# A change to a kernel

A Trainium2 kernel in raw Bass. Each change is traced through the code before it is run; then its result is given, and at the end why.

## The inputs

From the reference program:

~~~python
kernel_name = 'mk_xattn_seq_d2_seqx_r4_e37ab4'
~~~

The reference program's inputs, by name, type and shape:

~~~text
x: float32 [32, 128, 512]
ctx_2048: float32 [32, 128, 512]
mask_Bx1xSxS2_ff0: float32 [32, 1, 128, 128]
L0_xattn_w_qk: float32 [128, 128]
L0_xattn_w_v: float32 [128, 128]
L0_xattn_b_v: float32 [128]
L0_xattn_w_t: float32 [128, 128]
L0_xattn_b_t: float32 [128]
L1_xattn_Wq: float32 [512, 512]
L1_xattn_bq: float32 [512]
L1_xattn_Wk: float32 [512, 128]
L1_xattn_bk: float32 [128]
L1_xattn_Wv: float32 [512, 128]
L1_xattn_bv: float32 [128]
L1_xattn_Wo: float32 [512, 512]
L1_xattn_bo: float32 [512]
L1_xattn_gamma: float32 [512]
L1_xattn_beta: float32 [512]
~~~

## The kernel

This version passes the check below. Parts that the changes do not touch are left out, as marked.

~~~python
from contextlib import ExitStack
import numpy as np
import concourse.bass as bass
from concourse import mybir
F32 = mybir.dt.float32
F32R = mybir.dt.float32r
I32 = mybir.dt.int32
ALU = mybir.AluOpType
ACT = mybir.ActivationFunctionType
AX = mybir.AxisListType
P = 128
B = 32
PAIRS = B // 2
N = 512
KC = N // P
KV = 8
G = 4
HD = 16
SCALE = 0.25
COL_EPS = 1e-7
LN_EPS = 1e-6
# ... lines 22 to 25 left out
BW = P + 2
# ... lines 27 to 46 left out
WIDE_USES = (
# ... lines 48 to 50 left out
    ("tva12", 1), ("tva13", 1), ("mx20", 2), ("mx21", 2), ("mx22", 2), ("mx23", 2), ("mx30", 2), ("mx31", 2),
    ("mx32", 2), ("mx33", 2), ("wo1", 3), ("et0", 1), ("et1", 1), ("en11", 1), ("en12", 1), ("z0", 0),
    ("en13", 1), ("m", 2), ("b00", 1), ("b01", 1), ("st00", 2), ("st01", 2), ("st02", 2), ("st03", 2),
    ("st04", 2), ("k", 1), ("st05", 2), ("st06", 2), ("st07", 2), ("z1", 0), ("r0", 2), ("o00", 2), ("o01", 2),
    ("st10", 2), ("st11", 2), ("st12", 2), ("st13", 2), ("v", 1), ("st14", 2), ("st15", 2), ("b10", 1),
    ("b11", 1), ("st16", 2), ("r1", 2), ("st17", 2), ("o10", 2), ("o11", 2), ("vt", 1),
)
# ... lines 58 to 69 stand in the diff
    at, held = past
    held = {bank: (name, back + 1) for bank, (name, back) in held.items()}
    plan = {}
    for name, stage in uses:
        if stage in stages:
            bank = first + at
            plan[name] = (bank, *held.get(bank, (None, 0)))
            held[bank] = (name, 0)
            at = (at + 1) % slots
    return plan, (at, held)
def build_xattn(nc, x, ctx, mask, w_qk, w_v, w_t, b_t, Wq, Wk, Wv, Wo, bo, gamma, beta, columns, consts, out):
    es = ExitStack()
    with es:
        def sb(name, shape, dt=F32):
            return es.enter_context(nc.sbuf_tensor(name, shape, dt))
        def ps(name, shape):
            return es.enter_context(nc.psum_tensor(name, shape, F32))
# ... lines 87 to 103 left out
        att = sb("att", [P, 2, KC, N])
        setup = att[:].rearrange("p a b n -> p (a b n)")
# ... lines 106 to 113 left out
        wo_h = sb("wo_h", [P, G, N], F32R)
        wo_l = sb("wo_l", [P, G, N], F32R)
        bq_s = sb("bq_s", [P, G])
        bo_b = sb("bo_b", [P, N])
        gamma_b = sb("gamma_b", [P, N])
        beta_b = sb("beta_b", [P, N])
# ... lines 120 to 155 left out
        prob = sb("prob", [P, KV, G * P])
        sides = sb("sides", [P, 2, G * P])
        dens = sb("dens", [P, G * P])
        stage_o = prob[:, 0:G]
        stage_kv = x2[:].rearrange("p a j l -> p (a j l)").rearrange("p (w k c) -> p w k c", w=2, k=KC)
        all_masks = prob[:].rearrange("p k n -> p (k n)")
        res, outb = late[:, 0], late[:, 1]
# ... lines 163 to 168 stand in the diff
        yi = sb("yi", [P, 2], I32)
        banks = ps("banks", [P, GEN_SLOTS + WIDE_SLOTS, N])
        SEMS = dict(
            cw_copied=1, xh_done=2, x_split=2, yh_done=2, y_split=2, kb_done=1, kp_done=1, ta_done=4, tv_done=2, xrb_done=2, gam_done=2, out_ready=2, ln_var=6, ln_step=13,
            z_ps=2, tva_ps=8, et_ps=2, k_ps=1, v_ps=1, vt_ps=1, en_ps=8, b_ps=4,
            q_ps=4, r_ps=2, mx_ps=16, m_ps=1, st_ps=16, o_ps=4, wo_ps=2,
# ... lines 175 to 178 left out
            at_done=2, atl_done=2, res_done=2, bns_done=2, ln_sums=1, ln_guess=1,
        )
        sem = {k: es.enter_context(nc.semaphore(k)) for k in SEMS}
# ... lines 182 to 184 left out
        qstack_in = [es.enter_context(nc.semaphore(f"qstack_in{p}")) for p in range(KV // 2)]
        maxrow_in = es.enter_context(nc.semaphore("maxrow_in"))
        qstack_zeros = es.enter_context(nc.semaphore("qstack_zeros"))
        dens_in = es.enter_context(nc.semaphore("dens_in"))
        values_in = es.enter_context(nc.semaphore("values_in"))
        kstack_in = es.enter_context(nc.semaphore("kstack_in"))
        out_sem = [es.enter_context(nc.semaphore(f"out_done{j}")) for j in range(2)]
# ... lines 192 to 214 left out
        wo_high = es.enter_context(nc.semaphore("wo_high"))
        wo_ready = es.enter_context(nc.semaphore("wo_ready"))
# ... lines 217 to 225 stand in the diff
                return
            eng.wait_ge(sem[name], value)
        RELEASE = {}
        for j in range(2):
            RELEASE[f"z{j}"] = ("zl_done", j, 0)
            RELEASE[f"et{j}"] = ("etl_done", j, 1)
            RELEASE[f"r{j}"] = ("xr_done", j, 2)
# ... lines 233 to 255 left out
        def slot(plan, name):
            return plan[name][0]
        def wait_slot(eng, plan, name, i, have=None):
            _, prev, back = plan[name]
            if prev is not None:
                signal, n, stage = RELEASE[prev]
                if have is not None and have[0] == signal:
                    if (1 - back - stage) * SEMS[signal] + n <= have[1] * SEMS[signal] + have[2]:
                        return
                wait(eng, signal, i - back + 1 - stage, n)
# ... lines 266 to 272 left out
        LAST, past = plans((2, 3), past, LAST_GEN_USES, LAST_WIDE_USES)
        END, past = plans((3,), past, LAST_GEN_USES, LAST_WIDE_USES)
        block = es.enter_context(nc.Block())
        @block.sync
        def _(sp):
            def load_x(pair):
                sp.dma_start(xs[:], x[bass.ts(pair, 2)].rearrange("b c n -> c b n")).then_inc(x_in, 16)
            def load_y(pair):
                sp.dma_start(ys[:], ctx[bass.ts(pair, 2)].rearrange("b c n -> c b n")).then_inc(y_in, 16)
# ... lines 282 to 289 stand in the diff
                             outb[:, j:j + 1, :]).then_inc(out_sem[j], 16)
            def stack_q(q):
                if isinstance(q, int) and q == 0:
                    sp.wait_ge(qstack_zeros, 1)
                wait(sp, "qh_done", q, G - 1)
                wait(sp, "st_ps", q - 1, 15)
                for p in range(KV // 2):
# ... lines 297 to 299 left out
                wait(sp, "ql_done", q, G - 1)
# ... lines 301 to 303 left out
            def stack_maxima(q):
                wait(sp, "mrep_done", q, 0)
                sp.dma_start(qstack[96:P:MROW_STEP].rearrange("r p j g l -> r (p j g) l").bitcast(F32),
                             mrep[:].bitcast(F32)).then_inc(maxrow_in, 16)
            def gather_denominators(q, j):
                wait(sp, "side_done", q, 2 * j + 1)
                for odd in range(2):
                    sp.dma_start(dens[odd:P:2], sides[1 - odd:P:2, odd]).then_inc(dens_in, 16)
            def gather_values(q, j):
                sp.wait_ge(dens_in, (2 * q + j + 1) * 32)
                sp.dma_start(sides[1:P:2, 0], sides[1:P:2, 1]).then_inc(values_in, 16)
            def stack_k(i):
# ... lines 316 to 318 left out
                for p in range(KV // 2):
                    rows, heads = slice(32 * p, 32 * p + 32), slice(2 * p, 2 * p + 2)
# ... lines 321 to 369 left out
            def first_iteration(i, load_next, s1, s2, s3, setup=False):
                if s1:
                    next_mask(i)
                if load_next:
                    next_x(i)
                    next_y(i)
                if setup:
                    load_late_weights()
# ... lines 378 to 395 stand in the diff
            sp.dma_start(stage_kv[:, 0], Wk.rearrange("(k p) n -> p k n", p=P)).then_inc(wkv_in, 16)
            sp.dma_start(stage_kv[:, 1], Wv.rearrange("(k p) n -> p k n", p=P)).then_inc(wkv_in, 16)
            sp.dma_start(all_masks, mask.rearrange("b o l s -> (b o l s)").rearrange("(p f) -> p f", p=P)
                         ).then_inc(allmask_in, 16)
            first_iteration(0, True, True, False, False, setup=True)
            iteration(1, True, True, True, False)
            iteration(2, True, True, True, True)
# ... lines 403 to 410 stand in the diff
        def _(pool):
            one_col = one.broadcast_to([P, N])
# ... lines 413 to 417 left out
            def split_x(i, j):
# ... lines 419 to 421 left out
                nc.gpsimd.tensor_tensor(xh[:, j], xs[:, j], one_col, ALU.mult).then_inc(sem["xh_done"], 1)
# ... lines 423 to 444 left out
            def add_bias(i, j, h):
                wait(pool, "ta_raw", i, 4 * j + 2 * h + 1)
                part = ta[:, j, 2 * h:2 * h + 2, 0:X0]
                nc.gpsimd.tensor_tensor(part, part, cb_s[:].unsqueeze(1).broadcast_to([P, 2, X0]), ALU.add
                                        ).then_inc(sem["ta_done"], 1)
            def scale_values(i, j):
                wait(pool, "rowinv_done", i, j)
                wait(pool, "ta_done", i, 2 * j + 1)
                part = ta[:, j, :, 0:BW]
                nc.gpsimd.tensor_tensor(part, part, rowinv[:, j].unsqueeze(2).broadcast_to([P, KC, BW]), ALU.mult
# ... lines 455 to 461 stand in the diff
                wait(pool, "gam_done", q, j)
                nc.gpsimd.tensor_tensor(outb[:, j], outb[:, j], beta_b[:], ALU.add).then_inc(sem["out_ready"], 1)
            def variance(q):
                step = [0]
                def link(ins):
                    ins.then_inc(sem["ln_var"], 1)
                    wait(pool, "ln_var", q, step[0])
                    step[0] += 1
                op = nc.gpsimd.tensor_tensor
                v, t, dev = nv[:, 0], nv[:, 4], nv[:, 5]
                wait(pool, "bns_done", q, 1)
                wait(pool, "nrm_done", q - 1, 1)
# ... lines 474 to 482 left out
            def newton_root(q):
                step = [0]
                def link(ins):
                    ins.then_inc(sem["ln_step"], 1)
                    wait(pool, "ln_step", q, step[0])
                    step[0] += 1
                op = nc.gpsimd.tensor_tensor
                half, t, dev, shift = nv[:, 1], nv[:, 4], nv[:, 5], nv[:, 7]
# ... lines 491 to 496 left out
                op(shift, shift, nv[:, 6], ALU.mult).then_inc(sem["ln_step"], 1)
            def x2_low(i, j):
                wait(pool, "x2h_done", i, j)
                wait(pool, "v_ps", i, 0)
                nc.gpsimd.tensor_tensor(x2l[:, :, j], x2[:, :, j], x2h[:, :, j].bitcast(F32), ALU.subtract).then_inc(sem["x2l_done"], 1)
            def at_low(q, j):
                wait(pool, "ath_done", q, j)
                wait(pool, "wo_ps", q, j - 1)
                nc.gpsimd.tensor_tensor(atl[:], at[:].rearrange("p (g l) -> p g l", g=G), ath[:].bitcast(F32), ALU.subtract
                   ).then_inc(sem["atl_done"], 1)
# ... lines 507 to 546 left out
            def first_iteration(i, s1, s2, s3, split_next, setup=False):
# ... lines 548 to 565 left out
                if setup:
                    out_weights_low()
# ... lines 568 to 589 stand in the diff
            wait(pool, "yh_done", 0, 0)
            nc.gpsimd.tensor_tensor(yh[:, 1], ys[:, 1], one_col, ALU.mult).then_inc(sem["yh_done"], 1)
            wait(pool, "yh_done", 0, 1)
            wait(pool, "y_split", 0, 0)
            nc.gpsimd.tensor_tensor(yl[:, 1], ys[:, 1], yh[:, 1].bitcast(F32), ALU.subtract).then_inc(sem["y_split"], 1)
            pool.wait_ge(wt_copied, 1)
            nc.gpsimd.tensor_copy(cw_s[:, A0:X0], wtT_s).then_inc(cw_sides, 1)
            first_iteration(0, True, False, False, True, setup=True)
            pool.wait_ge(rows_in, 16 * 3)
            iteration(1, True, True, False, True)
            iteration(2, True, True, True, True)
# ... lines 601 to 608 stand in the diff
            pe.wait_ge(wqk_in, 16)
            mm(banks[:, GRAM_BANK, 0:P], wqk_s, wqk_s, start=True, stop=True).then_inc(gram_ps, 1)
# ... lines 611 to 613 left out
            def z_project(i, plan, j):
# ... lines 615 to 621 left out
                mm(o, gram_l[:], xh[:, j], start=False, stop=True).then_inc(sem["z_ps"], 1)
# ... lines 623 to 643 left out
            def attend(i, plan, j, h):
# ... lines 645 to 648 left out
                for half in range(2):
                    m = 2 * h + half
                    o = banks[:, slot(plan, name), half * 256:half * 256 + BW]
                    for n in range(KC):
                        last = mm(o, att[:, j, n, bass.ts(m, P)], ta[:, j, n, 0:BW], start=n == 0, stop=n == KC - 1)
                last.then_inc(sem["b_ps"], 1)
            def ctx_transpose(i, plan, j):
# ... lines 656 to 659 left out
                for k in range(KC):
                    last = nc.tensor.transpose(banks[:, slot(plan, name), bass.ts(k, P)], ys[:, j, bass.ts(k, P)], ident)
# ... lines 662 to 679 left out
            def q_project(q, plan, i, g):
                name = f"q{g}"
                if g == 0:
                    wait(pe, "x2l_done", q, 1)
                wait_slot(pe, plan, name, i)
                o = banks[:, slot(plan, name), 0:2 * P]
                for k in range(KC):
                    mm(o, wq_h[:, k, g], x2h[:, k], start=k == 0, stop=False)
                    mm(o, wq_h[:, k, g], x2l[:, k], start=False, stop=False)
                    last = mm(o, wq_l[:, k, g], x2h[:, k], start=False, stop=k == KC - 1)
                last.then_inc(sem["q_ps"], 1)
            def residual_transpose(q, plan, i, j):
                name = f"r{j}"
                wait(pe, "x2_done", q, j)
                wait_slot(pe, plan, name, i)
                for k in range(KC):
                    last = nc.tensor.transpose(banks[:, slot(plan, name), bass.ts(k, P)], x2[:, k, j], ident)
                last.then_inc(sem["r_ps"], 1)
# ... lines 698 to 717 left out
            def max_spread(q, plan, i):
                wait(pe, "mrow_done", q, 2)
                wait_slot(pe, plan, "m", i)
                mm(banks[:, slot(plan, "m"), 0:P], mrow[:].rearrange("x t o p j g -> x (t o p j g)"),
                   ident_r[:], start=True, stop=True).then_inc(sem["m_ps"], 1)
# ... lines 723 to 736 left out
            def values(q, plan, i, j, odd):
                name = f"o{j}{odd}"
                if j == 0 and odd == 0:
                    wait(pe, "v2_done", q, 3)
                wait(pe, "prob_done", q, 8 * j + 4 * odd + 3)
                wait_slot(pe, plan, name, i, have=("prob_done", -1, 8 * j + 4 * odd + 3))
                for p in range(KV // 2):
                    last = mm(banks[32 * p:32 * p + 32, slot(plan, name)], v2[:, j, 2 * p + odd], prob[:, 2 * p + odd],
                              start=True, stop=True, tile_position=(0, 32 * p))
                last.then_inc(sem["o_ps"], 1)
# ... lines 747 to 757 left out
                last.then_inc(sem["wo_ps"], 1)
# ... lines 759 to 846 left out
            def first_iteration(i, plan, s0, s1, s2, s3, masked):
# ... lines 848 to 868 left out
                if s0:
                    z_project(i, plan, 0)
                    z_project(i, plan, 1)
                if s1:
                    v_transpose(i, plan)
                    attend(i, plan, 0, 0)
# ... lines 875 to 919 stand in the diff
            mm(banks[:, SETUP_BANK, 0:P], wv_s, wtT_s, start=True, stop=True)
            mm(banks[:, SETUP_BANK, P:2 * P], b0_s.broadcast_to([P, P]), wtT_s, start=True, stop=True
# ... lines 922 to 926 left out
            def rest(masked):
# ... lines 928 to 933 left out
                with pe.Fori(3, PAIRS - 1) as i:
# ... lines 935 to 937 left out
                if masked:
                    pe.wait_ge(mask_in, (PAIRS - 1) * 16)
# ... lines 940 to 947 stand in the diff
                rest(False)
        @block.scalar
        def _(act):
            ident_f, copy_f, exp_f = ACT.Identity, ACT.Copy, ACT.Exp
            def z_high(i, plan, j):
                wait(act, "z_ps", i + 1, j)
                wait(act, "en_ps", i, 4 * j + 3)
                nc.scalar.activation(zh[:, j], banks[:, slot(plan, f"z{j}")], copy_f).then_inc(sem["zh_done"], 1)
            def exp_energy(i, plan, j, n):
# ... lines 957 to 959 left out
                wait(act, "b_ps", i - 1, 2 * j + 1)
                nc.scalar.activation(att[:, j, n], banks[:, slot(plan, f"en{j}{n}")], exp_f,
                                     bias=negmax[:, j, n:n + 1], accum_out=rowsum[:, j, n:n + 1]
# ... lines 963 to 974 left out
            def k_high(i, plan):
# ... lines 976 to 979 left out
                nc.scalar.activation(kh[:], banks[:, slot(plan, "k"), 0:2 * P].rearrange("p (j s) -> p j s", j=2),
                                     ident_f, bias=bk_s).then_inc(sem["kh_done"], 1)
            def v_biased(i, plan):
                wait(act, "v_ps", i, 0)
                wait(act, "vt_ps", i - 1, 0)
                nc.scalar.activation(vts[:], banks[:, slot(plan, "v"), 0:2 * P].rearrange("p (j s) -> p j s", j=2),
                                     ident_f, bias=bv_s).then_inc(sem["vts_done"], 1)
            def v_place(i, plan, j):
                wait(act, "vt_ps", i, 0)
                wait(act, "o_ps", i - 1, 3)
# ... lines 990 to 996 left out
            def x2_high(i, j):
                wait(act, "x2_done", i, j)
                wait(act, "v_ps", i, 0)
                nc.scalar.activation(x2h[:, :, j], x2[:, :, j], copy_f).then_inc(sem["x2h_done"], 1)
            def q_high(q, plan, g):
                wait(act, "q_ps", q, g)
                wait(act, "st_ps", q - 1, 15)
                nc.scalar.activation(qh[:, :, g], banks[:, slot(plan, f"q{g}"), 0:2 * P].rearrange("p (j l) -> p j l", j=2),
# ... lines 1005 to 1012 stand in the diff
                if p == 0:
                    wait(act, "o_ps", q, 2 * (j - 1) + odd)
                    if isinstance(q, int) and q == 0 and j == 0:
                        act.wait_ge(wo_ready, 1)
                nc.scalar.activation(prob[:, 2 * p + odd], banks[:, slot(plan, f"st{j}{kv}")], exp_f
# ... lines 1018 to 1025 stand in the diff
                wait(act, "wo_ps", q, j - 1)
                nc.scalar.activation(ath[:], at[:].rearrange("p (g l) -> p g l", g=G), copy_f
                                     ).then_inc(sem["ath_done"], 1)
            def normalise(q, j):
                wait(act, "ln_step", q, 12)
                store_before = q * 16
                if not isinstance(store_before, int) or store_before > 0:
                    act.wait_ge(out_sem[j], store_before)
                nc.scalar.activation(outb[:, j], res[:, j], ident_f, bias=nv[:, 7, j:j + 1], scale=nv[:, 6, j:j + 1]
                                     ).then_inc(sem["nrm_done"], 1)
# ... lines 1036 to 1129 left out
            def first_iteration(i, plan, s0, s1, s2, s3, setup=False):
# ... lines 1131 to 1160 left out
                if s0:
                    z_high(i, plan, 0)
                    z_high(i, plan, 1)
                if s1:
# ... lines 1165 to 1210 stand in the diff
                act.dma_start(dst, src).then_inc(w0_in, 16)
            act.wait_ge(one_ready, 1)
            nc.scalar.activation(warm[:], one[:], exp_f)
            act.wait_ge(x_in, 16)
            for j in range(2):
                nc.scalar.activation(xh[:, j], xs[:, j], copy_f).then_inc(sem["xh_done"], 1)
            act.wait_ge(y_in, 16)
            nc.scalar.activation(yh[:, 0], ys[:, 0], copy_f).then_inc(sem["yh_done"], 1)
# ... lines 1219 to 1221 left out
            nc.scalar.activation(cw_h[:], cw_s, copy_f).then_inc(cw_high, 1)
            first_iteration(0, FIRST, True, True, False, False, setup=True)
            iteration(1, SECOND, True, True, True, False)
            iteration(2, THIRD, True, True, True, True)
# ... lines 1226 to 1233 stand in the diff
            nc.vector.memset(cw_s[:, ONE:A0], 0.0)
            nc.vector.memset(cb_s[:, ONE:ONE + 1], 1.0)
            nc.vector.memset(cb_s[:, ONE + 1:ONE + 2], 0.0)
            dve.wait_ge(gram_ps, 1)
            cp(gram_h[:], banks[:, GRAM_BANK, 0:P]).then_inc(gram_high, 1)
            dve.wait_ge(gram_high, 1)
            tt(gram_l[:], banks[:, GRAM_BANK, 0:P], gram_h[:].bitcast(F32), ALU.subtract).then_inc(gram_ready, 1)
            def setup_splits():
                for j in range(2):
                    wait(dve, "xh_done", 0, j)
                    tt(xl[:, j], xs[:, j], xh[:, j].bitcast(F32), ALU.subtract).then_inc(sem["x_split"], 1)
                dve.wait_ge(wt_ps, 1)
                cp(wtT_s, banks[:, SETUP_BANK, 0:P]).then_inc(wt_copied, 1)
                wait(dve, "yh_done", 0, 0)
                tt(yl[:, 0], ys[:, 0], yh[:, 0].bitcast(F32), ALU.subtract).then_inc(sem["y_split"], 1)
# ... lines 1249 to 1319 left out
            def q_low(q, plan, g):
                wait(dve, "qh_done", q, g)
                wait(dve, "st_ps", q - 1, 15)
                stt(ql[:, :, g], banks[:, slot(plan, f"q{g}"), 0:2 * P].rearrange("p (j l) -> p j l", j=2),
                    bq_s[:, g:g + 1], qh[:, :, g].bitcast(F32), ALU.add, ALU.subtract).then_inc(sem["ql_done"], 1)
            def score_max(q, plan, g, p):
                wait(dve, "mx_ps", q, 4 * g + p)
                if g == 0 and p == 0:
                    wait(dve, "mrow_done", q - 1, 2)
                nc.vector.tensor_reduce(maxima[:, 0, :, p, :, g].rearrange("x o j -> x j o"),
                                        banks[:, slot(plan, f"mx{g}{p}")].rearrange("x (j o s) -> x j o s", j=2, o=2),
                                        AX.X, ALU.max, negate=True).then_inc(sem["max_done"], 1)
            def max_split(q):
# ... lines 1333 to 1341 left out
                with nc.allow_low_precision(reason="two addends whose difference is rounded once, as the low part"):
                    red(low, maxima[:].rearrange("x t o p j g -> x (o p j g) t"), AX.X, ALU.add).then_inc(sem["mrow_done"], 1)
            def max_rows(q, plan):
                wait(dve, "m_ps", q, 0)
                wait(dve, "st_ps", q - 1, 15)
                cp(mrep[:], banks[:, slot(plan, "m"), 0:P]).then_inc(sem["mrep_done"], 1)
            def inverse_denominators(q, j):
                dve.wait_ge(dens_in, (2 * q + j + 1) * 32)
                nc.vector.reciprocal(dens[:], dens[:]).then_inc(sem["dinv_done"], 1)
            def weigh_out(q, j):
                wait(dve, "dinv_done", q, j)
                dve.wait_ge(values_in, (2 * q + j + 1) * 16)
                wait(dve, "atl_done", q + j - 1, 1 - j)
                tt(at[:], sides[:, 0], dens[:], ALU.mult).then_inc(sem["at_done"], 1)
# ... lines 1356 to 1380 stand in the diff
                    energy_max(i, plan, 0, 0)
                    energy_max(i, plan, 0, 1)
                    energy_max(i, plan, 0, 2)
                    energy_max(i, plan, 0, 3)
                if s3:
                    inverse_denominators(i - 2, 1)
# ... lines 1387 to 1449 left out
            def first_iteration(i, plan, s0, s1, s2, s3, setup=False):
# ... lines 1451 to 1476 left out
                if s0:
                    z_low(i, plan, 0)
# ... lines 1479 to 1523 stand in the diff
            first_iteration(0, FIRST, True, True, False, False, setup=True)
            iteration(1, SECOND, True, True, True, False)
            iteration(2, THIRD, True, True, True, True)
# ... lines 1527 to 1535 stand in the diff
    for k in range(KV):
        c[HD * k:HD * (k + 1), C_KVMASK + k] = 1.0
# ... lines 1538 to 1542 left out
def kernel(x, ctx_2048, mask_Bx1xSxS2_ff0, L0_xattn_w_qk, L0_xattn_w_v, L0_xattn_b_v, L0_xattn_w_t, L0_xattn_b_t,
# ... lines 1544 to 1548 left out
    wo = np.asarray(L1_xattn_Wo).reshape(KV // 2, 2, G, HD, N).transpose(2, 0, 3, 1, 4).reshape(N, N)
# ... lines 1550 to 1564 left out
~~~

## The check

Each version is built for the chip and then run in the instruction-level simulator with its race detector on. The run must end, and the outputs must be finite and agree with the reference within bounds. A version can fail by a data race, a semaphore race, a deadlock, NaN or inf, wrong values, a read of memory that it has not written, or a refusal by the build. The simulator fills memory that was never written with NaN and refuses most reads of bytes that still belong to an earlier tile.

## Change 1, to the kernel above

~~~diff
--- before.py
+++ after.py
@@ -58,12 +58,12 @@
 LAST_GEN_USES = (
 )
 LAST_WIDE_USES = (
-    ("wo0", 3), ("q0", 2), ("q1", 2), ("mx00", 2), ("mx01", 2), ("mx02", 2), ("mx03", 2), ("q2", 2), ("q3", 2),
-    ("mx10", 2), ("mx11", 2), ("mx12", 2), ("mx13", 2), ("mx20", 2), ("mx21", 2), ("mx22", 2), ("mx23", 2),
-    ("mx30", 2), ("mx31", 2), ("mx32", 2), ("mx33", 2), ("wo1", 3), ("m", 2), ("st00", 2), ("st01", 2),
-    ("st02", 2), ("st03", 2), ("st04", 2), ("st05", 2), ("st06", 2), ("st07", 2), ("o00", 2), ("o01", 2),
-    ("st10", 2), ("st11", 2), ("st12", 2), ("st13", 2), ("st14", 2), ("st15", 2), ("st16", 2), ("st17", 2),
-    ("o10", 2), ("o11", 2), ("r0", 2), ("r1", 2),
+    ("r0", 2), ("r1", 2), ("q0", 2), ("q1", 2), ("mx00", 2), ("mx01", 2), ("mx02", 2), ("mx03", 2), ("q2", 2),
+    ("q3", 2), ("mx10", 2), ("mx11", 2), ("mx12", 2), ("mx13", 2), ("mx20", 2), ("mx21", 2), ("mx22", 2),
+    ("mx23", 2), ("mx30", 2), ("mx31", 2), ("mx32", 2), ("mx33", 2), ("wo0", 3), ("m", 2), ("wo1", 3),
+    ("st00", 2), ("st01", 2), ("st02", 2), ("st03", 2), ("st04", 2), ("st05", 2), ("st06", 2), ("st07", 2),
+    ("o00", 2), ("o01", 2), ("st10", 2), ("st11", 2), ("st12", 2), ("st13", 2), ("st14", 2), ("st15", 2),
+    ("st16", 2), ("st17", 2), ("o10", 2), ("o11", 2),
 )
 GEN_SLOTS, WIDE_SLOTS = 0, 8
 def ring(uses, first, slots, stages, past):
@@ -163,6 +163,11 @@
         at = sb("at", [P, N])
         ath = sb("ath", [P, G, P], F32R)
         atl = sb("atl", [P, G, P], F32R)
+        last_sides, last_dens, last_values = att[:, 0, 0:2], att[:, 0, 2], att[:, 1, 2:4]
+        last_res = att[:, 1, 0:2]
+        last_mv = sb("last_mv", [P, 2, 2])
+        last_nv = sb("last_nv", [P, 8, 2])
+        last_yi = sb("last_yi", [P, 2], I32)
         bns = sb("bns", [P, 2, 6])
         mv = sb("mv", [P, 2, 2])
         nv = sb("nv", [P, 8, 2])
@@ -217,9 +222,22 @@
         mask_sums_done = es.enter_context(nc.semaphore("mask_sums_done"))
         flag_marks = es.enter_context(nc.semaphore("flag_marks"))
         flags_in = es.enter_context(nc.semaphore("flags_in"))
-        last_rows = es.enter_context(nc.semaphore("last_rows"))
+        last_side = es.enter_context(nc.semaphore("last_side"))
+        last_inv = es.enter_context(nc.semaphore("last_inv"))
+        last_at = es.enter_context(nc.semaphore("last_at"))
+        last_ath = es.enter_context(nc.semaphore("last_ath"))
+        last_atl = es.enter_context(nc.semaphore("last_atl"))
+        last_means = [es.enter_context(nc.semaphore(f"last_mean{j}")) for j in range(2)]
+        last_step = es.enter_context(nc.semaphore("last_step"))
+        last_centred = [es.enter_context(nc.semaphore(f"last_centred{j}")) for j in range(2)]
+        last_scaled = [es.enter_context(nc.semaphore(f"last_scaled{j}")) for j in range(2)]
+        last_rows = [es.enter_context(nc.semaphore(f"last_rows{j}")) for j in range(2)]
         flag_ready = es.enter_context(nc.semaphore("flag_ready"))
         v2_ones = es.enter_context(nc.semaphore("v2_ones"))
+        def is_last(pair):
+            return isinstance(pair, int) and pair == PAIRS - 1
+        def rows_of(pair):
+            return last_res if is_last(pair) else res
         def wait(eng, name, pair, n):
             value = pair * SEMS[name] + (n + 1)
             if isinstance(value, int) and value <= 0:
@@ -282,8 +300,8 @@
             def load_mask(pair):
                 sp.dma_start(mk[:], mask[bass.ts(pair, 2)].rearrange("b o l s -> l (b o) s")).then_inc(mask_in, 16)
             def store(pair, j):
-                if j == 1 and isinstance(pair, int) and pair == PAIRS - 1:
-                    sp.wait_ge(last_rows, 3)
+                if is_last(pair):
+                    sp.wait_ge(last_rows[j], 1)
                 else:
                     wait(sp, "out_ready", pair, j)
                 sp.dma_start(out[bass.ds(pair * 2 + j, 1)].rearrange("b l h -> l b h"),
@@ -378,18 +396,24 @@
                     gather_flags()
                 if s1:
                     stack_k(i)
-            def last_iteration(i, load_next, s1, s2, s3, setup=False):
-                q = i - 1
-                if s2:
-                    stack_q(q)
-                    stack_maxima(q)
-                    gather_denominators(q, 0)
-                    gather_values(q, 0)
-                    gather_denominators(q, 1)
-                    gather_values(q, 1)
-                if s3:
-                    store(i - 2, 1)
-                    store(i - 2, 0)
+            def gather_last(j):
+                q = PAIRS - 1
+                side, den = (last_sides, last_dens) if j else (sides, dens)
+                for odd in range(2):
+                    wait(sp, "side_done", q, 2 * j + odd)
+                    sp.dma_start(den[odd:P:2], side[1 - odd:P:2, odd]).then_inc(dens_in, 16)
+                sp.wait_ge(last_side, j + 1)
+                sp.dma_start(last_values[1:P:2, j], side[1:P:2, 1]).then_inc(values_in, 16)
+            def last_pairs():
+                q = PAIRS - 1
+                stack_q(q)
+                stack_maxima(q)
+                gather_last(0)
+                gather_last(1)
+                store(q - 1, 0)
+                store(q - 1, 1)
+                store(q, 1)
+                store(q, 0)
             load_x(0)
             sp.dma_start(wqk_s, w_qk).then_inc(wqk_in, 16)
             load_y(0)
@@ -403,8 +427,7 @@
             with sp.Fori(3, PAIRS - 1) as i:
                 iteration(i, True, True, True, True)
             iteration(PAIRS - 1, False, True, True, True)
-            last_iteration(PAIRS, False, False, True, True)
-            last_iteration(PAIRS + 1, False, False, False, True)
+            last_pairs()
             for j in range(2):
                 sp.wait_ge(out_sem[j], 16 * PAIRS)
         @block.gpsimd
@@ -455,7 +478,8 @@
                                         ).then_inc(sem["tv_done"], 1)
             def residual_bias(q, j):
                 wait(pool, "xr_done", q, j)
-                nc.gpsimd.tensor_tensor(res[:, j], res[:, j], bo_b[:], ALU.add).then_inc(sem["xrb_done"], 1)
+                rows = rows_of(q)
+                nc.gpsimd.tensor_tensor(rows[:, j], rows[:, j], bo_b[:], ALU.add).then_inc(sem["xrb_done"], 1)
             def scale_shift(q, j):
                 wait(pool, "nrm_done", q, j)
                 nc.gpsimd.tensor_tensor(outb[:, j], outb[:, j], gamma_b[:], ALU.mult).then_inc(sem["gam_done"], 1)
@@ -568,22 +592,32 @@
                 if s1:
                     spread_k(i)
                     x2_low(i, 0)
-            def last_iteration(i, s1, s2, s3, split_next, setup=False):
-                q = i - 1
-                if s2:
-                    x2_low(q, 1)
-                if s3:
-                    at_low(i - 2, 1)
-                    variance(i - 2)
-                    newton_root(i - 2)
-                    scale_shift(i - 2, 0)
-                if s2:
-                    at_low(q, 0)
-                if s3 and (s1 or s2):
-                    scale_shift(i - 2, 1)
-                if s2:
-                    residual_bias(q, 0)
-                    residual_bias(q, 1)
+            def last_at_low(j, g):
+                pool.wait_ge(last_ath, 4 * j + g + 1)
+                wait(pool, "wo_ps", PAIRS - 1, j - 1)
+                nc.gpsimd.tensor_tensor(atl[:, g], at[:, bass.ts(g, P)], ath[:, g].bitcast(F32), ALU.subtract
+                                        ).then_inc(last_atl, 1)
+            def last_scale(j):
+                pool.wait_ge(last_centred[j], 1)
+                nc.gpsimd.tensor_tensor(outb[:, j], outb[:, j], gamma_b[:], ALU.mult).then_inc(last_scaled[j], 1)
+            def last_pairs():
+                q = PAIRS - 1
+                x2_low(q, 1)
+                at_low(q - 1, 1)
+                residual_bias(q, 0)
+                residual_bias(q, 1)
+                variance(q - 1)
+                newton_root(q - 1)
+                last_at_low(0, 0)
+                last_at_low(0, 1)
+                scale_shift(q - 1, 0)
+                last_at_low(0, 2)
+                last_at_low(0, 3)
+                scale_shift(q - 1, 1)
+                for g in range(G):
+                    last_at_low(1, g)
+                last_scale(0)
+                last_scale(1)
             pool.wait_ge(cst_in, 16)
             nc.gpsimd.tensor_copy(cw_s[:, X0:CW], ident).then_inc(cw_sides, 1)
             pool.wait_ge(y_in, 16)
@@ -601,8 +635,7 @@
             with pool.Fori(3, PAIRS - 1) as i:
                 iteration(i, True, True, True, True)
             iteration(PAIRS - 1, True, True, True, False)
-            last_iteration(PAIRS, False, True, True, False)
-            last_iteration(PAIRS + 1, False, False, True, False)
+            last_pairs()
         @block.tensor
         def _(pe):
             mm = nc.tensor.matmul
@@ -875,45 +908,41 @@
                     attend(i, plan, 0, 1)
                     attend(i, plan, 1, 0)
                     attend(i, plan, 1, 1)
-            def last_iteration(i, plan, s0, s1, s2, s3, masked):
-                q = i - 1
-                if s3:
-                    out_project(i - 2, plan, i, 0)
-                if s2:
-                    q_project(q, plan, i, 0)
-                    q_project(q, plan, i, 1)
-                    max_scores(q, plan, i, 0, masked)
-                    q_project(q, plan, i, 2)
-                    q_project(q, plan, i, 3)
-                    max_scores(q, plan, i, 1, masked)
-                    max_scores(q, plan, i, 2, masked)
-                    max_scores(q, plan, i, 3, masked)
-                if s3:
-                    out_project(i - 2, plan, i, 1)
-                if s2:
-                    max_spread(q, plan, i)
-                    scores(q, plan, i, 0, 0, masked)
-                    scores(q, plan, i, 0, 1, masked)
-                    scores(q, plan, i, 0, 2, masked)
-                    scores(q, plan, i, 0, 3, masked)
-                    scores(q, plan, i, 0, 4, masked)
-                    scores(q, plan, i, 0, 5, masked)
-                    scores(q, plan, i, 0, 6, masked)
-                    scores(q, plan, i, 0, 7, masked)
-                    values(q, plan, i, 0, 0)
-                    values(q, plan, i, 0, 1)
-                    scores(q, plan, i, 1, 0, masked)
-                    scores(q, plan, i, 1, 1, masked)
-                    scores(q, plan, i, 1, 2, masked)
-                    scores(q, plan, i, 1, 3, masked)
-                    scores(q, plan, i, 1, 4, masked)
-                    scores(q, plan, i, 1, 5, masked)
-                    scores(q, plan, i, 1, 6, masked)
-                    scores(q, plan, i, 1, 7, masked)
-                    values(q, plan, i, 1, 0)
-                    values(q, plan, i, 1, 1)
-                    residual_transpose(q, plan, i, 0)
-                    residual_transpose(q, plan, i, 1)
+            def last_out_project(j):
+                name = f"wo{j}"
+                wait_slot(pe, END, name, PAIRS + 1)
+                o = banks[:, slot(END, name)]
+                for g in range(G):
+                    pe.wait_ge(last_atl, 4 * j + g + 1)
+                    mm(o, ath[:, g], wo_h[:, g], start=g == 0, stop=False)
+                    mm(o, ath[:, g], wo_l[:, g], start=False, stop=False)
+                    last = mm(o, atl[:, g], wo_h[:, g], start=False, stop=g == G - 1)
+                last.then_inc(sem["wo_ps"], 1)
+            def last_pairs(masked):
+                i, q, plan = PAIRS, PAIRS - 1, LAST
+                residual_transpose(q, plan, i, 0)
+                residual_transpose(q, plan, i, 1)
+                q_project(q, plan, i, 0)
+                q_project(q, plan, i, 1)
+                max_scores(q, plan, i, 0, masked)
+                q_project(q, plan, i, 2)
+                q_project(q, plan, i, 3)
+                max_scores(q, plan, i, 1, masked)
+                max_scores(q, plan, i, 2, masked)
+                max_scores(q, plan, i, 3, masked)
+                out_project(q - 1, plan, i, 0)
+                max_spread(q, plan, i)
+                out_project(q - 1, plan, i, 1)
+                for kv in range(KV):
+                    scores(q, plan, i, 0, kv, masked)
+                values(q, plan, i, 0, 0)
+                values(q, plan, i, 0, 1)
+                for kv in range(KV):
+                    scores(q, plan, i, 1, kv, masked)
+                values(q, plan, i, 1, 0)
+                values(q, plan, i, 1, 1)
+                last_out_project(0)
+                last_out_project(1)
             first_iteration(-1, START, True, False, False, False, False)
             pe.wait_ge(wt_copied, 1)
             pe.wait_ge(w0_in, 16 * 3)
@@ -940,8 +969,7 @@
                 iteration(PAIRS - 1, NEXT_TO_LAST, False, True, True, True, masked)
                 if masked:
                     pe.wait_ge(mask_in, PAIRS * 16)
-                last_iteration(PAIRS, LAST, False, False, True, True, masked)
-                last_iteration(PAIRS + 1, END, False, False, False, True, masked)
+                last_pairs(masked)
             with pe.If(any_mask > 0):
                 rest(True)
             with pe.Else():
@@ -1005,8 +1033,9 @@
                                      ident_f, bias=bq_s[:, g:g + 1]).then_inc(sem["qh_done"], 1)
             def residual(q, plan, j):
                 wait(act, "r_ps", q, j)
-                wait(act, "nrm_done", q - 1, j)
-                nc.scalar.activation(res[:, j], banks[:, slot(plan, f"r{j}")], copy_f).then_inc(sem["xr_done"], 1)
+                if not is_last(q):
+                    wait(act, "nrm_done", q - 1, j)
+                nc.scalar.activation(rows_of(q)[:, j], banks[:, slot(plan, f"r{j}")], copy_f).then_inc(sem["xr_done"], 1)
             def exp_scores(q, plan, j, kv):
                 wait(act, "st_ps", q, 8 * j + kv)
                 odd, p = kv // 4, kv % 4
@@ -1018,8 +1047,12 @@
                                      ).then_inc(sem["prob_done"], 1)
             def keep_sums(q, plan, j, odd):
                 wait(act, "o_ps", q, 2 * j + odd)
-                wait(act, "at_done", q, j - 1)
-                nc.scalar.activation(sides[:, odd], banks[:, slot(plan, f"o{j}{odd}")], copy_f
+                side = last_sides if is_last(q) and j == 1 else sides
+                if is_last(q) and j == 1:
+                    wait(act, "b_ps", q, 3)
+                else:
+                    wait(act, "at_done", q, j - 1)
+                nc.scalar.activation(side[:, odd], banks[:, slot(plan, f"o{j}{odd}")], copy_f
                                      ).then_inc(sem["side_done"], 1)
             def at_high(q, j):
                 wait(act, "at_done", q, j)
@@ -1165,46 +1198,41 @@
                     v_place(i, plan, 0)
                     v_place(i, plan, 1)
                     x2_high(i, 0)
-            def last_iteration(i, plan, s0, s1, s2, s3, setup=False):
-                q = i - 1
-                if s2:
-                    x2_high(q, 1)
-                    q_high(q, plan, 0)
-                    q_high(q, plan, 1)
-                    q_high(q, plan, 2)
-                    q_high(q, plan, 3)
-                if s3:
-                    at_high(i - 2, 1)
-                if s2:
-                    exp_scores(q, plan, 0, 0)
-                    exp_scores(q, plan, 0, 1)
-                    exp_scores(q, plan, 0, 2)
-                    exp_scores(q, plan, 0, 3)
-                    exp_scores(q, plan, 0, 4)
-                    exp_scores(q, plan, 0, 5)
-                    exp_scores(q, plan, 0, 6)
-                    exp_scores(q, plan, 0, 7)
-                    keep_sums(q, plan, 0, 0)
-                    keep_sums(q, plan, 0, 1)
-                if s3:
-                    normalise(i - 2, 0)
-                if s2:
-                    exp_scores(q, plan, 1, 0)
-                    exp_scores(q, plan, 1, 1)
-                    exp_scores(q, plan, 1, 2)
-                    exp_scores(q, plan, 1, 3)
-                    exp_scores(q, plan, 1, 4)
-                    exp_scores(q, plan, 1, 5)
-                    exp_scores(q, plan, 1, 6)
-                    exp_scores(q, plan, 1, 7)
-                if s3 and (s1 or s2):
-                    normalise(i - 2, 1)
-                if s2:
-                    keep_sums(q, plan, 1, 0)
-                    keep_sums(q, plan, 1, 1)
-                    at_high(q, 0)
-                    residual(q, plan, 0)
-                    residual(q, plan, 1)
+            def last_at_high(j, g):
+                act.wait_ge(last_at, 4 * j + g + 1)
+                wait(act, "wo_ps", PAIRS - 1, j - 1)
+                nc.scalar.activation(ath[:, g], at[:, bass.ts(g, P)], copy_f).then_inc(last_ath, 1)
+            def last_centre(j):
+                act.wait_ge(last_means[j], 2)
+                act.wait_ge(out_sem[j], (PAIRS - 1) * 16)
+                nc.scalar.activation(outb[:, j], last_res[:, j], ident_f, bias=last_nv[:, 0, j:j + 1]
+                                     ).then_inc(last_centred[j], 1)
+            def last_pairs():
+                q, plan = PAIRS - 1, LAST
+                x2_high(q, 1)
+                residual(q, plan, 0)
+                residual(q, plan, 1)
+                for g in range(G):
+                    q_high(q, plan, g)
+                at_high(q - 1, 1)
+                for kv in range(KV):
+                    exp_scores(q, plan, 0, kv)
+                keep_sums(q, plan, 0, 0)
+                keep_sums(q, plan, 0, 1)
+                for kv in range(KV):
+                    exp_scores(q, plan, 1, kv)
+                last_at_high(0, 0)
+                normalise(q - 1, 0)
+                keep_sums(q, plan, 1, 0)
+                last_at_high(0, 1)
+                keep_sums(q, plan, 1, 1)
+                last_at_high(0, 2)
+                normalise(q - 1, 1)
+                last_at_high(0, 3)
+                for g in range(G):
+                    last_at_high(1, g)
+                last_centre(0)
+                last_centre(1)
             act.dma_start(cst[:], consts).then_inc(cst_in, 16)
             act.dma_start(wt_s, w_t).then_inc(wt_in, 16)
             for dst, src in ((wv_s, w_v), (cols[:], columns), (cb_s[:, A0:A0 + P], b_t.partition_broadcast(P))):
@@ -1226,8 +1254,7 @@
             with act.Fori(3, PAIRS - 1) as i:
                 iteration(i, FULL, True, True, True, True)
             iteration(PAIRS - 1, NEXT_TO_LAST, False, True, True, True)
-            last_iteration(PAIRS, LAST, False, False, True, True)
-            last_iteration(PAIRS + 1, END, False, False, False, True)
+            last_pairs()
         @block.vector
         def _(dve):
             tt, stt, cp = nc.vector.tensor_tensor, nc.vector.scalar_tensor_tensor, nc.vector.tensor_copy
@@ -1356,25 +1383,61 @@
             def residual_add(q, plan, j):
                 wait(dve, "wo_ps", q, j)
                 wait(dve, "xrb_done", q, j)
-                tt(res[:, j], banks[:, slot(plan, f"wo{j}")], res[:, j], ALU.add).then_inc(sem["res_done"], 1)
+                rows = rows_of(q)
+                tt(rows[:, j], banks[:, slot(plan, f"wo{j}")], rows[:, j], ALU.add).then_inc(sem["res_done"], 1)
             def row_statistics(q, j):
                 wait(dve, "res_done", q, j)
                 wait(dve, "ln_var", q - 1, 5)
-                nc.vector.bn_stats(bns[:, j], res[:, j]).then_inc(sem["bns_done"], 1)
+                nc.vector.bn_stats(bns[:, j], rows_of(q)[:, j]).then_inc(sem["bns_done"], 1)
             def root_guess(q):
                 wait(dve, "ln_var", q, 5)
                 nc.vector.tensor_scalar(yi[:], nv[:, 0].bitcast(I32), -0.5, 1597463007.0, ALU.mult, ALU.add
                                         ).then_inc(sem["ln_guess"], 1)
-            def finish_last_rows():
-                q = PAIRS - 1
-                wait(dve, "ln_step", q, 12)
-                dve.wait_ge(out_sem[1], q * 16)
-                nc.vector.tensor_scalar(outb[:, 1], res[:, 1], nv[:, 6, 1:2], nv[:, 7, 1:2], ALU.mult, ALU.add
-                                        ).then_inc(last_rows, 1)
-                dve.wait_ge(last_rows, 1)
-                tt(outb[:, 1], outb[:, 1], gamma_b[:], ALU.mult).then_inc(last_rows, 1)
-                dve.wait_ge(last_rows, 2)
-                tt(outb[:, 1], outb[:, 1], beta_b[:], ALU.add).then_inc(last_rows, 1)
+            def keep_last_values(j):
+                wait(dve, "side_done", PAIRS - 1, 2 * j)
+                cp(last_values[:, j], (last_sides if j else sides)[:, 0]).then_inc(last_side, 1)
+            def last_weigh(j, g):
+                q, den, c = PAIRS - 1, last_dens if j else dens, bass.ts(g, P)
+                if g == 0:
+                    dve.wait_ge(dens_in, (2 * q + j + 1) * 32)
+                nc.vector.reciprocal(den[:, c], den[:, c]).then_inc(last_inv, 1)
+                if g == 0:
+                    dve.wait_ge(values_in, (2 * q + j + 1) * 16)
+                if j == 0:
+                    wait(dve, "atl_done", q - 1, 1)
+                else:
+                    dve.wait_ge(last_atl, g + 1)
+                dve.wait_ge(last_inv, 4 * j + g + 1)
+                tt(at[:, c], last_values[:, j, c], den[:, c], ALU.mult).then_inc(last_at, 1)
+            def last_mean(j):
+                wait(dve, "bns_done", PAIRS - 1, j)
+                tt(last_mv[:, j], bns[:, j, 1:3], bns[:, j, 4:6], ALU.add).then_inc(last_means[j], 1)
+                dve.wait_ge(last_means[j], 1)
+                nc.vector.tensor_scalar(last_nv[:, 0, j:j + 1], last_mv[:, j, 0:1], -0.5, None, ALU.mult
+                                        ).then_inc(last_means[j], 1)
+            def last_root():
+                step = [0]
+                def link(ins):
+                    ins.then_inc(last_step, 1)
+                    step[0] += 1
+                    dve.wait_ge(last_step, step[0])
+                tsc = nc.vector.tensor_scalar
+                dev, v, half, t = (last_nv[:, k] for k in (1, 2, 3, 4))
+                link(tt(dev, bns[:, :, 1], bns[:, :, 4], ALU.subtract))
+                link(stt(t, dev, 0.25, dev, ALU.mult, ALU.mult))
+                link(stt(dev, last_mv[:, :, 1], 1.0 / N, t, ALU.mult, ALU.add))
+                link(tsc(v, dev, LN_EPS, None, ALU.add))
+                link(tsc(half, v, -0.5, None, ALU.mult))
+                link(tsc(last_yi[:], v.bitcast(I32), -0.5, 1597463007.0, ALU.mult, ALU.add))
+                for old, new in ((last_yi[:].bitcast(F32), last_nv[:, 5]), (last_nv[:, 5], last_nv[:, 6]),
+                                 (last_nv[:, 6], last_nv[:, 7])):
+                    link(tt(t, old, old, ALU.mult))
+                    link(tt(dev, t, half, ALU.mult))
+                    link(stt(new, dev, 1.5, old, ALU.add, ALU.mult))
+            def last_out(j):
+                dve.wait_ge(last_scaled[j], 1)
+                stt(outb[:, j], outb[:, j], last_nv[:, 7, j:j + 1], beta_b[:], ALU.mult, ALU.add
+                    ).then_inc(last_rows[j], 1)
             def iteration(i, plan, s0, s1, s2, s3, setup=False):
                 q = i - 1
                 if s1:
@@ -1479,45 +1542,41 @@
                     z_low(i, plan, 1)
                 if s1:
                     layer0_out(i, plan, 1)
-            def last_iteration(i, plan, s0, s1, s2, s3, setup=False):
-                q = i - 1
-                if s3:
-                    inverse_denominators(i - 2, 1)
-                    weigh_out(i - 2, 1)
-                if s2:
-                    q_low(q, plan, 0)
-                if s3:
-                    residual_add(i - 2, plan, 0)
-                if s2:
-                    score_max(q, plan, 0, 0)
-                    score_max(q, plan, 0, 1)
-                    score_max(q, plan, 0, 2)
-                    q_low(q, plan, 1)
-                    q_low(q, plan, 2)
-                    score_max(q, plan, 0, 3)
-                    score_max(q, plan, 1, 0)
-                    score_max(q, plan, 1, 1)
-                    q_low(q, plan, 3)
-                    score_max(q, plan, 1, 2)
-                    score_max(q, plan, 1, 3)
-                    score_max(q, plan, 2, 0)
-                    score_max(q, plan, 2, 1)
-                    score_max(q, plan, 2, 2)
-                    score_max(q, plan, 2, 3)
-                    score_max(q, plan, 3, 0)
-                    score_max(q, plan, 3, 1)
-                    score_max(q, plan, 3, 2)
-                    score_max(q, plan, 3, 3)
-                    max_split(q)
-                    max_rows(q, plan)
-                if s3:
-                    row_statistics(i - 2, 0)
-                    residual_add(i - 2, plan, 1)
-                    row_statistics(i - 2, 1)
-                    root_guess(i - 2)
-                if s2:
-                    inverse_denominators(q, 0)
-                    weigh_out(q, 0)
+            def last_pairs():
+                q, plan = PAIRS - 1, LAST
+                inverse_denominators(q - 1, 1)
+                weigh_out(q - 1, 1)
+                q_low(q, plan, 0)
+                q_low(q, plan, 1)
+                for p in range(KV // 2):
+                    score_max(q, plan, 0, p)
+                q_low(q, plan, 2)
+                for p in range(KV // 2):
+                    score_max(q, plan, 1, p)
+                q_low(q, plan, 3)
+                for g in (2, 3):
+                    for p in range(KV // 2):
+                        score_max(q, plan, g, p)
+                max_split(q)
+                max_rows(q, plan)
+                for j in range(2):
+                    residual_add(q - 1, plan, j)
+                    row_statistics(q - 1, j)
+                root_guess(q - 1)
+                keep_last_values(0)
+                for g in range(3):
+                    last_weigh(0, g)
+                keep_last_values(1)
+                last_weigh(0, 3)
+                for g in range(G):
+                    last_weigh(1, g)
+                for j in range(2):
+                    residual_add(q, END, j)
+                    row_statistics(q, j)
+                    last_mean(j)
+                last_root()
+                last_out(1)
+                last_out(0)
             setup_splits()
             first_iteration(-1, START, True, False, False, False)
             setup_columns()
@@ -1527,9 +1586,7 @@
             with dve.Fori(3, PAIRS - 1) as i:
                 iteration(i, FULL, True, True, True, True)
             iteration(PAIRS - 1, NEXT_TO_LAST, False, True, True, True)
-            last_iteration(PAIRS, LAST, False, False, True, True)
-            last_iteration(PAIRS + 1, END, False, False, False, True)
-            finish_last_rows()
+            last_pairs()
 def shape_constants():
     c = np.zeros((P, C_ALL), np.float32)
     c[:, C_ID:C_ID + P] = np.eye(P)
~~~

### Trace

1. Hunks in order.
 - LAST_WIDE_USES reordered: r0, r1 first; wo0, m, wo1 before st00.
 - New views of `att` (last_sides, last_dens, last_values, last_res) and small tiles last_mv, last_nv, last_yi.
 - `last_rows` becomes two semaphores; thirteen other semaphores are added, with is_last and rows_of.
 - SP: store waits last_rows[j]; gather_last and last_pairs.
 - Pool: residual_bias uses rows_of; last_at_low, last_scale, last_pairs.
 - PE: last_out_project, last_pairs.
 - ACT: residual and keep_sums switch buffers; last_at_high, last_centre, last_pairs.
 - DVE: residual_add and row_statistics use rows_of; keep_last_values, last_weigh, last_mean, last_root, last_out.

2. Bank ring. WIDE_SLOTS is 8. LAST positions: r0 0, r1 1, q0 2, q1 3, mx00-03 4-7, q2 8, q3 9, mx10-33 10-21, wo0 22, m 23, wo1 24, st00-07 25-32, o00 33, o01 34, st10-17 35-42, o10 43, o11 44. END: wo0 45, wo1 46. The PE call order matches this list. The last eight earlier uses are b10, b11, st16, r1, st17, o10, o11, vt, so r0 follows b10 with back 1: 16-1+1-1 = pair 15. wo0 follows mx20: 16+1-2 = 15. st05 follows wo0: 16+1-3 = res_done of 14. END wo0 follows st12, called with i=17, back 1: 17-1+1-2 = 15, prob_done. All name real releases.

3. Can that ring deadlock? q2 and q3 take r0's and r1's banks, released by xr_done of pair 15; ACT runs both residuals before q_high. mx22 and mx23 need q_low 2 and 3; DVE runs q_low 3 after row 1's maxima, and mx13 precedes mx22 on PE. st05 and st07 need residual_add(14, 0/1), which DVE runs after max_rows; that needs only m at position 23. out_project(14,1) needs at_high(14,1), placed after four q_high and before the exps. x2_low(15,1) leads on Pool. No cycle here.

4. `att` overlays. [P,2,KC,N] gives [P,2,512] for att[:,0,0:2], plus att[:,0,2], att[:,1,2:4] and att[:,1,0:2]: disjoint. The printed reader of `att` is attend on PE. keep_sums waits `b_ps` for 15*4+4 = 64. residual lost its nrm_done wait: is attend still reading? It waits r_ps of 15, incremented by a transpose issued after attend; the Trainium skill's TensorE page says matmuls start and complete in program order. nrm_done guarded only `res`, which pair 15 no longer writes. last_values is written after side_done(15,0), and last_dens after side_done(15,2), both behind PE work of pair 15.

5. gather_last drops the old SP wait on dens_in before the values DMA. Could the j=1 DMAs fill the count DVE awaits for j=0? DVE waits 31*32. The first j=1 DMA needs side_done(15,2), from keep_sums(1,0), which on ACT follows last_at_high(0,0), which waits last_at 1. That increment follows DVE's dens_in 992 and values_in 496 waits, so both are already met. Against pair 14: side_done(15,0) follows at_done 30, hence DVE's earlier waits and its last read of dens. The suspicion closes on `act.wait_ge(last_at, 4 * j + g + 1)`.

6. The values path. DVE copies side[:,0] and increments last_side; SP waits j+1, then overwrites odd partitions from side[1:P:2,1], already covered by side_done 2j+1. DVE reads after values_in 31*16, then 32*16. For j=0 `sides` is not written again, since j=1 goes to last_sides. Even partitions hold side 0 and odd ones side 1, as before.

7. Chunked at, ath, atl. last_weigh(0,g) waits atl_done(14,1) = 30, so at's readers are done. last_weigh(1,g) waits last_atl g+1, after Pool's read of that chunk and, through last_ath, ACT's. last_at_high(0,g) waits wo_ps 30; (1,g) waits 31. Pool has the same. PE waits last_atl 4j+g+1 per chunk, which implies ath too, and accumulates twelve matmuls with start only at the first. Reciprocal to multiply waits last_inv 4j+g+1.

8. Cross-engine order late on. ACT: lah00, normalise(14,0), sums10, lah01, sums11, lah02, normalise(14,1), lah03, then lah1g. DVE: root_guess(14), values0, weigh 00-02, values1, weigh 03, weigh 1g. Pool: newton(14), low00, low01, scale_shift 0, low02, low03, scale_shift 1, low1g. values1 needs sums10, which precedes lah03. scale_shift 0 needs normalise 0, ahead of lah01. Newton needs root_guess, which needs variance; variance needs bns_done of 14, all earlier in their queues. normalise(14) needs out_sem 14*16, pair 13's stores from iteration 15. PE's last_out_project(0) needs low03; lah10 then needs wo_ps 31. It progresses.

9. Output tail. last_centre waits out_sem[j] 240, so store(14,j) is complete; SP issues those after gather_last(1), which needs only last_side 2. store(15,j) cannot pre-fill that count, because it follows last_rows[j], behind last_scaled and last_centred. DVE runs last_out(1) first and SP stores (15,1) first. Totals reach 256.

10. Statistics. row_statistics(15) waits ln_var of 14 before overwriting bns. last_mean(1) waits bns_done for both. Sum of means times -0.5 is the negative mean; variance is sum/N + 0.25*dev². half is -0.5v, and each Newton step gives old*(1.5 - 0.5*v*old²). Three steps end in last_nv[:,7]; each of the 15 links waits on last_step. Output is (res-mean)*gamma*root+beta. Index 0, read by ACT, is never rewritten. The bn_stats layout used by the old variance lies in unprinted lines; the new code's use is self-consistent with mean and summed squares per half.

11. Legality and space. New tiles add 88 bytes per partition. All Pool operands are SBUF; PSUM inputs appear once per DVE op. The yi expression keeps the passing form. The full semaphore total is not printable; thirteen net additions plus one are modest beside 256.

12. Weighing: the riskiest accesses are the `att` overlays and the shared dens_in count; the first closes on r_ps and b_ps after attend, the second on last_at before side_done(15,2). Remaining doubt is unprinted readers of att, the semaphore total and bn_stats layout. The forecast is a pass.

Verdict before the run: it passes the check (chance of passing: 88 in 100).

### Result

The version passed the check.

## Why change 1 passed

A near version failed with a data race:

~~~text
PsumBankConflict: PSUM bank conflict (core 0): DVE READ(banks) and the earlier Activation READ(banks) both use PSUM bank 2, partitions 0-31, and nothing orders them: the earlier instruction is Activation instruction #925 and engine DVE is only synchronized with Activation instructions through #920.
Prior Instruction I-5935 : ACT Activation wait:S[at_done]>=30 out=[dt.float32@sides_set:[[1024, 128], [1, 512]]] in=[dt.float32@banks_set+1024:[[4096, 128], [1, 512]], 0, 1, 0] func=ActivationFunctionType.Copy  update:S[side_done]++1
[cut]
~~~

From that version to this one:

~~~diff
--- before.py
+++ after.py
@@ -939,6 +939,4 @@
                 values(q, plan, i, 0, 1)
                 for kv in range(KV):
-                    if kv == 6:
-                        pe.wait_ge(last_side, 1)
                     scores(q, plan, i, 1, kv, masked)
                 values(q, plan, i, 1, 0)
@@ -1397,6 +1395,6 @@
                                         ).then_inc(sem["ln_guess"], 1)
             def keep_last_values(j):
-                wait(dve, "o_ps", PAIRS - 1, 2 * j)
-                cp(last_values[:, j], banks[:, slot(LAST, f"o{j}0")]).then_inc(last_side, 1)
+                wait(dve, "side_done", PAIRS - 1, 2 * j)
+                cp(last_values[:, j], (last_sides if j else sides)[:, 0]).then_inc(last_side, 1)
             def last_weigh(j, g):
                 q, den, c = PAIRS - 1, last_dens if j else dens, bass.ts(g, P)
~~~

The tight spot is PSUM bank ownership when DVE needs `o00` and `o10`, which ACT is evacuating. Here `keep_last_values` waits `side_done` for `2 * j` and copies `(last_sides if j else sides)[:, 0]`. DVE therefore reads SBUF after ACT's copy has completed, and ACT is the only engine shown reading those output banks.

The near version waited `o_ps` and copied `banks[:, slot(LAST, f"o{j}0")]`. PE's increment releases ACT's `keep_sums` and DVE alike. The message shows this: the ACT instruction waits `S[at_done]>=30` (15*2 + 0, so j=0) and copies from bank 2 to the start of `sides`, which is the `o00` copy. DVE was synchronised only through ACT #920, not #925. The DVE instruction is not named; `keep_last_values(0)` is likely.

The rule comes from the message and the Trainium skill's PSUM page: two engines may not access one bank and quadrant together, two reads included. The page measures ScalarE and VectorE reads colliding on trn2.

The near version also needed `pe.wait_ge(last_side, 1)` at `kv == 6`, because `st16` (position 41) reuses the bank of `o00` (position 33). With no DVE read of the bank, that extra wait has no DVE reader to protect. The release entry for `o00` is in left-out lines.

The trace in hindsight. The forecast was right, but no step tested ACT and DVE reading one bank. Step 6 noted that DVE copies `side[:,0]` and step 4 the `side_done` wait, without naming the bank conflict they avoid.

Step 1, "thirteen other semaphores are added": twelve (5 single, 2 means, 1 step, 2 centred, 2 scaled). Step 11, "thirteen net additions plus one": thirteen net, 12 + 2 - 1. Step 9, "needs only last_side 2": `gather_last(1)` also waits `side_done` for `2 * j + odd`, n = 2 and 3.

Steps 2, 4, 10 and 11 rest partly on left-out releases, `att` readers, the `bn_stats` layout and the semaphore total. The pass settles these for the check.

To carry over. When a change makes a second engine use a matmul result, check that it does not read the PSUM bank under the same PE semaphore as the engine evacuating it; both being reads does not make it safe. Reading the SBUF copy after that engine's own completion semaphore avoids the conflict.
